# A change to a kernel

A Trainium2 kernel in raw Bass. Each change is traced through the code before it is run; then its result is given, and at the end why.

## The inputs

From the reference program:

~~~python
kernel_name = 'mk_xattn_ffn_d2_seqx_r8_4af31b'
~~~

The reference program's inputs, by name, type and shape:

~~~text
x: float32 [32, 128, 128]
ctx_1024: float32 [32, 120, 128]
L0_xattn_in_proj_weight: float32 [384, 128]
L0_xattn_in_proj_bias: float32 [384]
L0_xattn_out_proj_weight: float32 [128, 128]
L0_xattn_out_proj_bias: float32 [128]
L0_xattn_lambda_q1: float32 [4]
L0_xattn_lambda_k1: float32 [4]
L0_xattn_lambda_q2: float32 [4]
L0_xattn_lambda_k2: float32 [4]
L0_ffn_w_qkv: float32 [128, 384]
L0_ffn_w_o: float32 [128, 128]
L0_ffn_g1: float32 [128]
L0_ffn_b1: float32 [128]
L0_ffn_wg: float32 [128, 8]
L0_ffn_w1: float32 [8, 128, 512]
L0_ffn_bb1: float32 [8, 512]
L0_ffn_w2: float32 [8, 512, 128]
L0_ffn_bb2: float32 [8, 128]
L0_ffn_g2: float32 [128]
L0_ffn_b2: float32 [128]
L1_xattn_Wq: float32 [128, 128]
L1_xattn_bq: float32 [128]
L1_xattn_Wk: float32 [128, 128]
L1_xattn_bk: float32 [128]
L1_xattn_Wv: float32 [128, 128]
L1_xattn_bv: float32 [128]
L1_xattn_Wo: float32 [128, 128]
L1_xattn_bo: float32 [128]
L1_ffn_router_w: float32 [4, 128, 4]
L1_ffn_router_b: float32 [4, 4]
L1_ffn_ln_g: float32 [4, 4, 128]
L1_ffn_ln_b: float32 [4, 4, 128]
L1_ffn_w1: float32 [4, 4, 128, 512]
L1_ffn_b1: float32 [4, 4, 512]
L1_ffn_w2: float32 [4, 4, 512, 128]
L1_ffn_b2: float32 [4, 4, 128]
~~~

## The kernel

This version passes the check below. Parts that the changes do not touch are left out, as marked.

~~~python
from contextlib import ExitStack
import concourse.bass as bass
from concourse import mybir
F32 = mybir.dt.float32
BF16 = mybir.dt.bfloat16
F32R = mybir.dt.float32r
I32 = mybir.dt.int32
ALU = mybir.AluOpType
ACT = mybir.ActivationFunctionType
AX = mybir.AxisListType
P = 128
HEADS = 16
HD = P // HEADS
QUAD = 32
BANK = 512
EPS = 1e-5
LAMBDA_INIT = 0.2
CB = 4
CT = CB * P
NEG = -1.0e30
def after(eng, sem, value):
    if not isinstance(value, int) or value > 0:
        eng.wait_ge(sem, value)
# ... lines 24 to 27 left out
        self.eng, self.sem, self.base, self.n = eng, sem, 0, 0
# ... lines 29 to 46 left out
def attention(nc, env, tag, NB, S, NS, causal, diff, norm, d):
    nb = 1 if diff else 2
    N = NB // nb
    prep, route, merge = d.get("prep"), d.get("route"), d.get("merge")
    JJ = 8 if diff else 4
    SCALE = 1.0 / float(P // NS) ** 0.5
    X, H, ident = env.X, env.H, env.ident
    VW = QUAD
    QW, KW = nb * P, nb * S
    with ExitStack() as ctx:
        def sb(name, shape, dt=F32):
            return ctx.enter_context(nc.sbuf_tensor(f"{tag}_{name}", shape, dt))
        def ps(name, shape):
            return ctx.enter_context(nc.psum_tensor(f"{tag}_{name}", shape, F32))
        sems = []
        def sem(name):
            sems.append(ctx.enter_context(nc.semaphore(f"{tag}_{name}")))
            return sems[-1]
        wT = sb("wT", [P, 4, P])
# ... lines 66 to 73 left out
        shift = sb("shift", [P, 2, NW])
        QK = sb("QK", [P, 3, QW + KW])
# ... lines 76 to 83 stand in the diff
        rec = sb("rec", [P, 2, 16])
        att = sb("att", [P, nb, P])
        attT = sb("attT", [P, QW])
        if causal:
            srcT = sb("srcT", [P, 2, QW])
# ... lines 89 to 92 left out
        else:
            srcT = sb("srcT", [P, 2, QW + KW])
            xn = sb("xn", [P, 2, nb, P])
            cx = sb("cx", [P, 3, nb, P])
# ... lines 97 to 102 stand in the diff
            blank = sb("blank", [P, CT])
        if route:
            R8 = route["rank"].shape[1]
            hT = sb("hT", [P, QW])
# ... lines 107 to 141 left out
        psS = ps("psS", [P, BANK])
        psT = ps("psT", [P, BANK])
# ... lines 144 to 157 left out
        qbd_ready = sem("qbd_ready")
# ... lines 159 to 165 stand in the diff
        e_ready = sem("e_ready")
# ... lines 167 to 175 left out
        dve_chain = sem("dve_chain")
# ... lines 177 to 184 stand in the diff
            lam_exp = sem("lam_exp")
        if norm:
            zn_ready = sem("zn_ready")
        if causal:
# ... lines 189 to 197 left out
        if route:
# ... lines 199 to 203 left out
            lg_ready = sem("lg_ready")
# ... lines 205 to 216 left out
            x_merged = sem("x_merged")
# ... lines 218 to 224 stand in the diff
        def normed(p):
            return [(p + 4, xn_ready)] + ([(p - 2, zn_ready)] if norm else []) + ([(p + 6, zm_ready)] if merge else [])
        def group(n, last):
            for q, slots in enumerate(GROUPS if route else ()):
                if n == slots[-1] or (not last and n in slots):
                    return q
            return None
# ... lines 232 to 241 left out
        def _(sp):
            if diff:
                sp.dma_start(X[:, 0:4, :], d["x"][0:4].rearrange("b t c -> t b c")).then_inc(x_first, 16)
            sp.dma_start(wT[:, :, :], d["w"]).then_inc(w_in, 16)
            if not causal:
                sp.dma_start(qkb[:, :], d["qkb"]).then_inc(w_in, 16)
                sp.dma_start(bv[:, :], d["bv"]).then_inc(w_in, 16)
                sp.dma_start(bo[:, :], d["bo"].partition_broadcast(P)).then_inc(w_in, 16)
# ... lines 250 to 252 left out
            def load_context(n):
                after(sp, src_transposed, n - 2)
                sp.dma_start(cx[0:S, n % 3, :, :],
                             d["ctx"][nb * n:nb * n + nb].rearrange("b s c -> s b c")).then_inc(ctx_in[n % 3], 16)
# ... lines 257 to 267 left out
            def load_part(i):
                m, which = i // 2, i % 2
                after(sp, part_ready, i - 1)
                to = raw[:, i % 2, :]
# ... lines 272 to 314 left out
        def _(pool):
            chain = Chain(pool, pool_chain)
            def split_part(i):
                pool.wait_ge(raw_in[i % 2], 16 * (i // 2 + 1))
                after(pool, part_out[i % 2], 16 * (i // 2))
                src, to = raw[:, i % 2, :], parts[:, i % 2, :, :]
# ... lines 321 to 331 left out
            def gather(n):
                after(pool, y_merged, n - 1)
                for k in range(nb):
                    for c in range(2):
                        b = nb * n + k
                        nc.gpsimd.indirect_dma_start(ya[:, n % 2, k, c, :], None, merge["from"],
                                                     bass.IndirectOffsetOnAxis(ap=env.pos[:, b, c:c + 1], axis=0)
                                                     ).then_inc(y_in[n % 2], 16)
# ... lines 340 to 354 left out
            def add_bias(n):
                pool.wait_ge(xn_ready, n + 1)
                nc.gpsimd.tensor_tensor(X[:, nb * n:nb * n + nb, :], X[:, nb * n:nb * n + nb, :],
                                        bo[:, :].unsqueeze(1).to_broadcast([P, nb, P]), ALU.add).then_inc(bo_added, 1)
# ... lines 359 to 387 left out
            if not causal:
                pool.wait_ge(w_in, 16 * n_w)
            if merge:
                pool.wait_ge(g_in, 16)
            if route:
                pool.wait_ge(b2_in, 16)
            for p in range(FIRST, LAST):
                if has(p + 1):
                    queries(p + 1, 0)
                    queries(p + 1, 1)
                if merge and has(p + 4):
                    merge_add(p + 4)
                if causal and has(p - 4):
# ... lines 401 to 408 stand in the diff
                        if n in slots:
# ... lines 410 to 416 stand in the diff
                if has(p + 2):
# ... lines 418 to 422 left out
        def _(act):
            def source(n):
# ... lines 425 to 427 left out
                nc.scalar.activation(srcT[:, n % 2, :], psS[:, 0:w], ACT.Copy).then_inc(srcT_ready, 1)
            def projections(n):
                act.wait_ge(qk_projected, n + 1)
                after(act, b_full, 8 * (n - 2))
                if causal:
                    nc.scalar.activation(QK[:, n % 3, :], psS[:, 0:QW + KW], ACT.Copy).then_inc(qk_ready, 1)
                    return
                nc.scalar.activation(QK[:, n % 3, QW:QW + KW], psS[:, QW:QW + KW], ACT.Identity, bias=qkb[:, 1:2])
                nc.scalar.activation(QK[:, n % 3, 0:QW], psS[:, 0:QW], ACT.Identity,
                                     bias=qkb[:, 0:1]).then_inc(qk_ready, 1)
            def value_rows(n):
                act.wait_ge(v_projected, n + 1)
                after(act, pv_done, 4 * (n - 2))
                nc.scalar.activation(Va[0:S, n % 3, :, 0:HD], psS[0:S, 0:QW].rearrange("s (h e) -> s h e", e=HD),
# ... lines 442 to 449 stand in the diff
                    act.wait_ge(b_full, 8 * n + 2 * rnd + a + 1)
                    after(act, pv_done, 4 * n + rnd - 1)
                    nc.scalar.activation(E[0:S, 2 * (rnd % 2) + a, :], psB[0:S, a, :], ACT.Exp).then_inc(e_ready, 1)
            def values_out(n, k):
                act.wait_ge(pv_done, 4 * n + 2 * k + 2)
                after(act, back_done, 2 * (n - 1) + k + 1)
                nc.scalar.activation(OTs[:, k, :], psO[:, k, :], ACT.Copy).then_inc(ot_ready, 1)
# ... lines 457 to 459 left out
            def head_norm(n):
                p = n - 4
                act.wait_ge(shift_ready, p - FIRST + 1)
# ... lines 463 to 467 left out
            def tail_norm(n):
                p = n + 2
                act.wait_ge(shift_ready, p - FIRST + 1)
# ... lines 471 to 474 left out
            def merge_norm(n):
                p = n - 6
                act.wait_ge(shift_ready, p - FIRST + 1)
# ... lines 478 to 480 left out
            def route_turned(n):
                act.wait_ge(h_transposed, n + 1)
                after(act, logits_full, n)
                nc.scalar.activation(hT[:, :], psT[:, 0:QW], ACT.Copy).then_inc(hT_ready, 1)
            def route_exp(q):
                act.wait_ge(gap_ready, q + 1)
                after(act, pos_ready, q)
                m = slice(0, nb * len(GROUPS[q]))
                nc.scalar.activation(ew[:, m], gap[:, m], ACT.Exp).then_inc(ew_ready, 1)
            if diff:
# ... lines 491 to 493 left out
            for p in range(FIRST, LAST):
# ... lines 495 to 502 stand in the diff
                    values_out(p - 1, 1)
# ... lines 504 to 509 left out
                if has(p):
# ... lines 511 to 525 stand in the diff
        def _(dve):
            chain = Chain(dve, dve_chain)
            def statistics(p, at, parts, last):
                r = (p - FIRST) % 2
# ... lines 530 to 537 left out
            def head_stats(n):
# ... lines 539 to 543 left out
                statistics(p, HEADN, [X[:, nb * n + k, :] for k in range(nb)], not (merge and has(p + 6)))
            def shifts(p):
                r = p - FIRST
                dve.wait_ge(rstd_ready, r + 1)
# ... lines 548 to 566 stand in the diff
                                               (psT if k else psS)[:, 0:P], ALU.mult, ALU.add).then_inc(nmT_ready, 1)
            def tail_att(n, k):
                O = psO[:, k, :].rearrange("t (n e) -> t n e", e=QUAD)
                done = (2 * n + k) * (2 if diff else 1)
# ... lines 571 to 582 left out
                to = att[:, 0, :].rearrange("t (q j k m) -> t q j k m", q=2, j=2, k=2)[:, :, :, k, :]
# ... lines 584 to 595 left out
            def tail_add(n):
                dve.wait_ge(y_ready, n + 1)
                y = psT[:, 0:QW].rearrange("t (b c) -> t b c", b=nb)
                mine = slice(nb * n, nb * n + nb)
                if causal:
                    dve.wait_ge(xn_ready, n + 1)
# ... lines 602 to 608 stand in the diff
                p = n + 2
                dve.wait_ge(x_done, n + 1)
                apart(nc, env)
                statistics(p, TAILN, [z[:, n % 3, k, :] if causal else X[:, nb * n + k, :] for k in range(nb)],
                           not has(p + 4) and not (merge and has(p + 6)))
            def route_read(n):
# ... lines 615 to 619 left out
                nc.vector.tensor_copy(lg[:, u:u + nb, :], psT[:, o:o + nb * R8].rearrange("t (j e) -> t j e", e=R8)
                                      ).then_inc(lg_ready, 1)
            def route_choice(q, src, top, mine):
                link, tt = chain.link, nc.vector.tensor_tensor
# ... lines 624 to 630 left out
            def route_first(q):
                dve.wait_ge(lg_ready, GROUPS[q][-1] + 1)
                route_choice(q, lg, m1, k1)
            def route_second(q):
# ... lines 635 to 639 left out
                nc.vector.tensor_tensor(gap[:, m], m2[:, m], m1[:, m], ALU.subtract).then_inc(gap_ready, 1)
                after(dve, prefix_full, q)
                nc.vector.tensor_tensor(kb[:, m, :], k1[:, m, :], k2[:, m, :], ALU.add).then_inc(picked, 1)
            def route_count(q):
                link, tt = chain.link, nc.vector.tensor_tensor
# ... lines 645 to 652 left out
            def route_place(q):
                link, tt = chain.link, nc.vector.tensor_tensor
# ... lines 655 to 664 left out
                tt(env.wab[:, 1, mine_all], env.wab[:, 0, mine_all], ew[:, m], ALU.mult).then_inc(pos_ready, 1)
            def merge_first(n):
                dve.wait_ge(y_in[n % 2], 64 * (n // 2 + 1))
                after(dve, x_merged, n - 1)
                for k in range(nb):
                    b = nb * n + k
                    mm = nc.vector.scalar_tensor_tensor(zm[:, n % 2, k, :], ya[:, n % 2, k, 0, :], env.wab[:, 0, b:b + 1], H[:, b, :],
                                                        ALU.mult, ALU.add)
                mm.then_inc(y_first, 1)
            def merge_second(n):
                dve.wait_ge(y_first, n + 1)
                for k in range(nb):
                    b = nb * n + k
                    mm = nc.vector.scalar_tensor_tensor(zm[:, n % 2, k, :], ya[:, n % 2, k, 1, :], env.wab[:, 1, b:b + 1],
                                                        zm[:, n % 2, k, :], ALU.mult, ALU.add)
                mm.then_inc(y_merged, 1)
# ... lines 681 to 687 stand in the diff
            if not causal:
                chain.link(nc.vector.tensor_scalar(qkb[:, 0:1], qkb[:, 0:1], SCALE, None, ALU.mult))
            chain.link(nc.vector.memset(Va[:, :, :, :], 0.0))
            if diff:
# ... lines 692 to 695 left out
                chain.link(nc.vector.tensor_tensor(nlam[:, :], le[:, 1:2], le[:, 0:1], ALU.subtract))
                chain.link(nc.vector.tensor_scalar(nlam[:, :], nlam[:, :], -LAMBDA_INIT, None, ALU.add))
                chain.link(nc.vector.tensor_scalar(bv[:, :], bv[:, :], 1.0 - LAMBDA_INIT, None, ALU.mult))
                chain.link(nc.vector.scalar_tensor_tensor(bv[:, :], bv[:, :], nlam[:, 0:1], bv[:, :],
# ... lines 700 to 708 stand in the diff
                if norm and has(p - 2):
                    tail_stats(p - 2)
                if group(p - 5, True) is not None:
# ... lines 712 to 723 stand in the diff
                    head_max(p + 1, 2)
                if has(p - 1):
                    tail_attT(p - 1)
# ... lines 727 to 741 stand in the diff
        @block.tensor
        def _(pe):
# ... lines 744 to 804 left out
            def scores_shifted(n, rnd):
                k = rnd // 2
                pe.wait_ge(nmT_ready, 2 * n + k + 1)
                for j in range(4):
                    for a in range(2):
# ... lines 810 to 812 left out
                        if j == 3:
                            mm.then_inc(b_full, 1)
# ... lines 815 to 840 left out
            def maxima(n, k):
                pe.wait_ge(m_ready, 2 * n + k + 1)
                if k:
# ... lines 844 to 850 stand in the diff
                    mm = nc.tensor.transpose(psO[:, k, P * q:P * q + P], OTs[:, k, P * q:P * q + P], ident[:, :])
                mm.then_inc(back_done, 1)
            def turn_att(n):
                pe.wait_ge(att_ready, 2 * n + 2)
                after(pe, x_done, n)
                pe.wait_ge(nmT_ready, min(2 * n + 4, 2 * N))
# ... lines 857 to 862 left out
            def route_turn(n):
                if has(n):
                    pe.wait_ge(h_done, n + 1)
                pe.wait_ge(nmT_ready, min(2 * (n + 5), 2 * N))
# ... lines 867 to 885 left out
            def route_logits(n):
# ... lines 887 to 890 left out
                for k in range(nb):
                    mm = nc.tensor.matmul(psT[:, o + R8 * k:o + R8 * k + R8], hT[:, P * k:P * k + P], rw[:, :],
                                          start=True, stop=True)
                mm.then_inc(logits_full, 1)
            def project_out(n):
# ... lines 896 to 904 stand in the diff
            if route:
                pe.wait_ge(r_in, 16 * n_r)
            for p in range(-2, LAST):
# ... lines 908 to 929 left out
                    route_logits(p - 4)
# ... lines 931 to 943 stand in the diff
    X, H, ident = env.X, env.H, env.ident
    post = L == 1
# ... lines 946 to 948 left out
    FT = 4
# ... lines 950 to 957 stand in the diff
        def ps(name, shape):
            return ctx.enter_context(nc.psum_tensor(f"{tag}_{name}", shape, F32))
        sems = []
        def sem(name):
            sems.append(ctx.enter_context(nc.semaphore(f"{tag}_{name}")))
            return sems[-1]
        gd = nc.dram_tensor(f"{tag}_gd", (2, E, CT), F32).ap()
        WB = 1 if post else 2
# ... lines 966 to 971 left out
        xT = sb("xT", [P, CT])
# ... lines 973 to 978 left out
        wk = sb("wk", [P, 2, CB, E])
# ... lines 980 to 982 left out
        gap = sb("gap", [P, CB])
# ... lines 984 to 992 stand in the diff
        yT = sb("yT", [P, 2, CT])
# ... lines 994 to 1006 left out
        psR = ps("psR", [P, FT, BANK])
        psY = ps("psY", [P, 2, BANK])
        psH = ps("psH", [P, BANK])
# ... lines 1010 to 1022 left out
        lg_ready = sem("lg_ready")
# ... lines 1024 to 1031 stand in the diff
        xhi_ready = sem("xhi_ready")
        xlo_ready = sem("xlo_ready")
        r_full = sem("r_full")
        h_ready = sem("h_ready")
        hlo_ready = sem("hlo_ready")
# ... lines 1037 to 1054 left out
        def head(n):
            return 0 < n < K
# ... lines 1057 to 1061 left out
        def _(sp):
            def load_expert(m):
                after(sp, w_ready, 2 * (m - 1))
                if not post:
                    after(sp, b1_ready, m - 1)
                sp.dma_start(raw[:, m % 2, W1, :], d["w1"][m]).then_inc(raw_in[m % 2], 16)
# ... lines 1068 to 1075 stand in the diff
                after(sp, yg_ready, g - 2)
                sp.dma_start(gs[:, g % 3, :], gd[n % 2, e].partition_broadcast(P)).then_inc(gs_in[g % 3], 16)
# ... lines 1078 to 1113 left out
        def _(pool):
            chain = Chain(pool, pool_chain)
            link = chain.link
            tt = nc.gpsimd.tensor_tensor
# ... lines 1118 to 1127 left out
            def normalize(n):
                rstds(n)
                after(pool, xh_transposed, n)
                link(tt(z[:, :, :], H[:, mine(n), :], mv[:, :, 0:1].to_broadcast([P, CB, P]), ALU.subtract))
                tt(z[:, :, :], z[:, :, :], rstd[:, :].unsqueeze(2).to_broadcast([P, CB, P]),
# ... lines 1133 to 1145 stand in the diff
                if e > 1:
                    pool.wait_ge(y_summed, k * (E - 1) + e - 1)
                tt(yT[:, k % 2, :], yT[:, k % 2, :], yg[:, e % 2, :], ALU.add).then_inc(y_summed, 1)
            def split_expert(m, which):
                l, e = m // E, m % E
                src, to = raw[:, m % 2, which, :], ws[:, l % 2, e, which, :, :]
# ... lines 1152 to 1157 left out
                tt(to[:, HI, :], src, env.zero[:, 0:1].to_broadcast([P, FT * P]), ALU.add).then_inc(w_high, 1)
                pool.wait_ge(w_high, 2 * m + which + 1)
                tt(to[:, LO, :], src, to[:, HI, :], ALU.subtract).then_inc(w_ready, 1)
            def affine(k):
# ... lines 1162 to 1164 left out
                tt(X[:, mine(k), :], X[:, mine(k), :], z[:, :, :], ALU.add).then_inc(x_out, 1)
            def residual(k):
                pool.wait_ge(z_read, k + 1)
                tt(X[:, mine(k), :], X[:, mine(k), :], H[:, mine(k), :], ALU.add).then_inc(x_out, 1)
# ... lines 1169 to 1201 left out
        def _(act):
            def head_x(n):
                act.wait_ge(x_transposed, n + 1)
                after(act, logits_full, n)
                nc.scalar.activation(xT[:, :], psH[:, :], ACT.Copy).then_inc(xT_ready, 1)
# ... lines 1207 to 1209 left out
            def high_part(n, bank):
                after(act, r_full, FT * E * (n - 1))
                nc.scalar.activation(xe[:, n % 2, HI, :], bank[:, :], ACT.Copy).then_inc(xhi_ready, 1)
# ... lines 1213 to 1218 left out
            def gelus(g, f):
                l, e = g // (E * NCH), g % E
# ... lines 1221 to 1230 stand in the diff
            act.wait_ge(c_in, 16 * n_c)
# ... lines 1232 to 1254 left out
        def _(dve):
# ... lines 1256 to 1261 left out
            def split_weights(m):
# ... lines 1263 to 1265 left out
                for which, src in ((W1, raw[:, m % 2, W1, :] if post else wt[:, :]), (W2, raw[:, m % 2, W2, :])):
                    nc.vector.tensor_copy(ws[:, 0, m, which, HI, :], src).then_inc(w_high, 1)
                    dve.wait_ge(w_high, 2 * m + which + 1)
                    nc.vector.tensor_tensor(ws[:, 0, m, which, LO, :], src, ws[:, 0, m, which, HI, :],
                                            ALU.subtract).then_inc(w_ready, 1)
# ... lines 1271 to 1282 left out
            def head_low(n):
                dve.wait_ge(xhi_ready, n + 1)
                bank = psH if post else psZ
                nc.vector.tensor_tensor(xe[:, n % 2, LO, :], bank[:, :], xe[:, n % 2, HI, :],
                                        ALU.subtract).then_inc(xlo_ready, 1)
            def head_logits(n):
                dve.wait_ge(logits_full, n + 1)
                full = psH[:, 0:CB * E].rearrange("t (j e) -> t j e", e=E)
                if post:
                    nc.vector.tensor_copy(lg[:, :, :], full).then_inc(lg_ready, 1)
                else:
                    l = layer(n)
                    nc.vector.tensor_tensor(lg[:, :, :], full,
                                            rb[:, l * E:l * E + E].unsqueeze(1).to_broadcast([P, CB, E]),
                                            ALU.add).then_inc(lg_ready, 1)
            def route_pick(n):
                dve.wait_ge(lg_ready, n + 1)
                after(dve, comb_ready, n)
                for src, top, mask in ((lg, m1, k1), (l2, m2, k2)):
# ... lines 1302 to 1306 left out
                    link(nc.vector.tensor_tensor(t1[:, :, :], t1[:, :, :], row(rank[:, :]), ALU.mult))
# ... lines 1308 to 1320 stand in the diff
                at = layer(k) * E + e
# ... lines 1322 to 1327 left out
                to = yg[:, e % 2, :] if e else yT[:, k % 2, :]
# ... lines 1329 to 1356 left out
            if not post:
                whole_bias(0, psH)
            head_low(0)
# ... lines 1360 to 1368 stand in the diff
                for e in range(E):
# ... lines 1370 to 1375 left out
                    if e == 2 and head(n) and post:
                        head_low(n)
# ... lines 1378 to 1387 stand in the diff
                    if e == 0 and head(n) and not post:
# ... lines 1389 to 1404 left out
                finish_norm(K - 1)
# ... lines 1406 to 1412 stand in the diff
            def head_logits(n):
# ... lines 1414 to 1422 left out
            def head_xh(n):
                pe.wait_ge(xh_ready, n + 1)
                after(pe, z_read, n - 1)
# ... lines 1426 to 1436 stand in the diff
                for f in range(FT):
                    mm = nc.tensor.matmul(bank[:, f:f + 1], raw[:, m % 2, W1, P * f:P * f + P], lnb[:, m:m + 1],
# ... lines 1439 to 1444 left out
            def step(g):
# ... lines 1446 to 1453 left out
                if g > 0:
                    i = g - 1
                    ko, eo = i // E, i % E
# ... lines 1457 to 1463 stand in the diff
                        if f == 0:
                            after(pe, yg_ready, i - 1)
                        pe.wait_ge(hlo_ready, FT * i + f + 1)
# ... lines 1467 to 1485 left out
            if not post:
                pe.wait_ge(xT_ready, 1)
                bias_fold(0, psH)
# ... lines 1489 to 1497 stand in the diff
                n = k + 1
                for e in range(E):
                    g = k * E + e
# ... lines 1501 to 1508 stand in the diff
                    if e == 0 and head(n):
                        head_x(n)
                    if e == AT["logits"] and head(n):
# ... lines 1512 to 1519 stand in the diff
                        bias_fold(folded(k) - 1, psZ)
            step(G)
# ... lines 1522 to 1524 left out
def experts(nc, env, tag, E, T, d):
    ident = env.ident
    FT = 4
    HI, LO = 0, 1
    WB, XB = 4, 3
# ... lines 1530 to 1532 left out
    with ExitStack() as ctx:
        def sb(name, shape, dt=F32):
            return ctx.enter_context(nc.sbuf_tensor(f"{tag}_{name}", shape, dt))
        def ps(name, shape):
            return ctx.enter_context(nc.psum_tensor(f"{tag}_{name}", shape, F32))
        sems = []
        def sem(name):
            sems.append(ctx.enter_context(nc.semaphore(f"{tag}_{name}")))
            return sems[-1]
# ... lines 1542 to 1544 left out
        h32 = sb("h32", [P, FT, CT])
        hp = sb("hp", [P, 2, 2, FT, CT], F32R)
# ... lines 1547 to 1557 left out
        psR = ps("psR", [P, FT, BANK])
# ... lines 1559 to 1568 left out
        h_ready = sem("h_ready")
        hlo_ready = sem("hlo_ready")
# ... lines 1571 to 1609 left out
        def _(act):
# ... lines 1611 to 1614 left out
            def gelus(t, f):
                bias = ws[:, t % WB, 4 * BANK + f:4 * BANK + f + 1].bitcast(F32)
# ... lines 1617 to 1620 left out
                nc.scalar.activation(hp[:, t % 2, HI, f, :], psR[:, f, :], ACT.Gelu_apprx_tanh,
                                     bias=bias).then_inc(h_ready, 1)
# ... lines 1623 to 1629 left out
        def _(dve):
            chain = Chain(dve, dve_chain)
            link, tt = chain.link, nc.vector.tensor_tensor
# ... lines 1633 to 1681 left out
        def _(pe):
# ... lines 1683 to 1700 left out
            def step(t):
# ... lines 1702 to 1705 left out
                for f in range(FT):
# ... lines 1707 to 1711 left out
                    if t > 0:
# ... lines 1713 to 1716 left out
                        pe.wait_ge(hlo_ready, FT * i + f + 1)
# ... lines 1718 to 1731 left out
def build(nc, a, NB, S):
    with ExitStack() as ctx:
        env = Env()
        env.NB = NB
# ... lines 1736 to 1741 stand in the diff
        env.minus_half = ctx.enter_context(nc.sbuf_tensor("minus_half", [P, 1], F32))
        E8 = a["c_rank8"].shape[1]
        T8 = 2 * NB // CB + E8 - 1
        env.pos = ctx.enter_context(nc.sbuf_tensor("pos", [P, NB, 2], I32))
        env.wab = ctx.enter_context(nc.sbuf_tensor("wab", [P, 2, NB], F32))
        env.base = ctx.enter_context(nc.sbuf_tensor("base", [P, E8], F32))
        env.lay = ctx.enter_context(nc.sbuf_tensor("lay", [P, 2 * E8 + E8 * E8 + T8], F32))
        env.scattered = ctx.enter_context(nc.semaphore("scattered"))
        blocks = NB // CB * E8 + T8 - 2 * NB // CB
        rows = nc.dram_tensor("rows", (blocks, P, CT), F32).ap()
        parts8 = nc.dram_tensor("parts8", (E8, P, 4 * BANK + 8), F32).ap()
        const_in = ctx.enter_context(nc.semaphore("const_in"))
        with nc.Block() as block:
# ... lines 1755 to 1764 stand in the diff
            wide, x=a["x"], ctx=a["ctx"], w=a["xa0_w"], qkb=a["xa0_qkb"], bv=a["xa0_bv"], bo=a["xa0_bo"],
            lam=[a[f"lam{n}"] for n in range(4)], prep=dict(w1=a["m0_w1"], w2=a["m0_w2"], bias=a["m0_bias"], to=parts8,
                                                            rows=rows)))
        attention(nc, env, "sa", NB, P, HEADS, True, False, True, dict(
            narrow, sel=a["c_selw"], w=a["sa_w"], cm=a["c_cm"], part_of=a["c_part_of"], gb=a["sa_gb"],
            route=dict(rw=a["m0_rw"], rank=a["c_rank8"], tri=a["c_tri"], base=a["c_base8"], b2=a["m0_b2"], lay=a["c_lay8"],
                       to=rows.rearrange("b p (j c) -> (b p j) c", c=P))))
        experts(nc, env, "m0", E8, T8, dict(rows=rows, w=parts8))
        attention(nc, env, "xa1", NB, S, HEADS, False, False, True, dict(
            narrow, ctx=a["ctx"], w=a["xa1_w"], qkb=a["xa1_qkb"], bv=a["xa1_bv"], bo=a["xa1_bo"],
            merge={"g": a["m0_g"], "from": rows.rearrange("b p (j c) -> (b p j) c", c=P)}))
        mixture(nc, env, "m1", a["c_rank4"].shape[1], a["m1_b2"].shape[1] // a["c_rank4"].shape[1], dict(
            {n: a[f"m1_{n}"] for n in ("w1", "w2", "b1", "b2", "rw", "lng", "lnb", "rb")},
            rank=a["c_rank4"], out=a["out"]))
# ... lines 1779 to 1785 stand in the diff
        dims = P // ns
        heads = ((r(P) % QUAD) // dims)[:, None] == r(QUAD // dims)[None, :]
        rest = -((r(P) % QUAD) // 4 == 1).astype("float32")
        c[f"mask{ns}"] = NP.concatenate([heads, rest[:, None]], 1).astype("float32")
# ... lines 1790 to 1805 left out
def kernel(**inputs):
# ... lines 1807 to 1812 left out
    S = i["ctx_1024"].shape[1]
# ... lines 1814 to 1848 left out
~~~

## The check

Each version is built for the chip and then run in the instruction-level simulator with its race detector on. The run must end, and the outputs must be finite and agree with the reference within bounds. A version can fail by a data race, a semaphore race, a deadlock, NaN or inf, wrong values, a read of memory that it has not written, or a refusal by the build. The simulator fills memory that was never written with NaN and refuses most reads of bytes that still belong to an earlier tile. The race detector takes semaphore waits and drains, with what follows from them, as order. Queue order serves between TensorE's matmuls and transposes, except in the row-tile case below; on another engine it does not order a compute instruction's write after an earlier compute instruction's read, whatever the distance. It also counts as data races, when nothing orders them, two engines on one PSUM bank and 32-partition quadrant, reads included; two matmuls from different row tiles of one tiling mode into one bank and quadrant; and two Pool instructions in which different Q7 cores both read or both write the same 16 partitions, the cores being counted from each operand's start partition. A wait on an engine's compute instruction covers its earlier compute instructions. Most reads of SBUF or PSUM bytes last written under another tensor's name are refused, padding included.

## Change 1, to the kernel above

~~~diff
--- before.py
+++ after.py
@@ -76,8 +76,11 @@
         Va = sb("Va", [P, 3, nb * HEADS, VW])
         Kbd = sb("Kbd", [P, 2, 2, 4, S])
         Qbd = sb("Qbd", [P, 2, 2, 4, P])
-        M = sb("M", [P, 2, P])
-        hiT = sb("hiT", [P, 2, P], BF16)
+        M = sb("M", [P, 2, 16 if diff else P])
+        if diff:
+            nM = sb("nM", [P, 2, P], BF16)
+        else:
+            hiT = sb("hiT", [P, 2, P], BF16)
         nMT = sb("nMT", [P, 2, P], BF16)
         E = sb("E", [P, 4, 4 * P])
         OTs = sb("OTs", [P, 2, BANK])
@@ -97,6 +100,8 @@
             qkb = sb("qkb", [P, 2])
             bv = sb("bv", [P, 1])
             bo = sb("bo", [P, P])
+            if not diff:
+                one = sb("one", [1, P])
         if prep:
             raw = sb("raw", [P, 2, BANK])
             parts = sb("parts", [P, 2, 2, BANK], F32R)
@@ -159,7 +164,10 @@
         a_full = sem("a_full")
         a_free = sem("a_free")
         m_ready = sem("m_ready")
-        hiT_ready = sem("hiT_ready")
+        if diff:
+            m_high = sem("m_high")
+        else:
+            hiT_ready = sem("hiT_ready")
         m_transposed = sem("m_transposed")
         nmT_ready = sem("nmT_ready")
         b_full = sem("b_full")
@@ -177,8 +185,8 @@
         pool_chain = sem("pool_chain")
         if not causal:
             ctx_in = [sem("ctx_in0"), sem("ctx_in1"), sem("ctx_in2")]
+        if diff:
             bo_added = sem("bo_added")
-        if diff:
             x_first = sem("x_first")
             x_rest = sem("x_rest")
             lam_dots = sem("lam_dots")
@@ -218,7 +226,7 @@
         n_w = 1 + (0 if causal else 3) + (4 if diff else 0)
         n_c = 2 + (3 if causal else 0)
         n_r = 5
-        FIRST = -6 if merge else -4
+        FIRST = -7 if merge else -4
         LAST = N + (7 if route else 3 if norm else 2)
         def has(n):
             return 0 <= n < N
@@ -401,8 +409,8 @@
                     tail_affine(p - 4)
                 if p > FIRST and norms(p - 1):
                     rstds(p - 1)
-                if merge and has(p + 6):
-                    gather(p + 6)
+                if merge and has(p + 7):
+                    gather(p + 7)
                 if route:
                     for q, slots in enumerate(GROUPS):
                         n = p - 6 - slots[-1] + slots[0]
@@ -410,7 +418,7 @@
                             scatter(n)
                 if prep and 0 <= p < 2 * prep["w1"].shape[0]:
                     split_part(p)
-                if not causal and has(p + 2):
+                if diff and has(p + 2):
                     add_bias(p + 2)
                 if route and has(p + 2):
                     add_b2(p + 2)
@@ -442,8 +450,12 @@
                                      ACT.Copy).then_inc(v_ready, 1)
             def maxima(n, k):
                 act.wait_ge(m_transposed, 2 * n + k + 1)
+                bank = psT if k else psS
+                if diff:
+                    after(act, b_full, 8 * (n - 1) + 4 * k + 4)
+                    nc.scalar.activation(nMT[:, k, :], bank[:, 0:P], ACT.Copy).then_inc(nmT_ready, 1)
+                    return
                 after(act, nmT_ready, 2 * (n - 1) + k + 1)
-                bank = psT if k else psS
                 nc.scalar.activation(hiT[:, k, :], bank[:, 0:P], ACT.Copy).then_inc(hiT_ready, 1)
             def exps(n, rnd):
                 for a in range(2):
@@ -495,8 +507,6 @@
                 if has(p):
                     exps(p, 0)
                     maxima(p, 1)
-                if group(p - 5, True) is not None:
-                    route_exp(group(p - 5, True))
                 if has(p + 2):
                     source(p + 2)
                 if has(p - 1):
@@ -511,15 +521,19 @@
                     exps(p, 2)
                 if has(p + 2):
                     value_rows(p + 2)
+                if group(p - 5, True) is not None:
+                    route_exp(group(p - 5, True))
                 if has(p):
                     values_out(p, 0)
                     exps(p, 3)
-                if has(p + 1):
+                if has(p + 1) and not diff:
                     maxima(p + 1, 0)
                 if has(p + 3):
                     head_norm(p + 3)
                 if merge and has(p + 5):
                     merge_norm(p + 5)
+                if has(p + 1) and diff:
+                    maxima(p + 1, 0)
                 if norm and has(p - 3):
                     tail_norm(p - 3)
         @block.vector
@@ -548,19 +562,30 @@
                 nc.vector.scalar_tensor_tensor(shift[:, r % 2, :], mv[:, r % 2, :, 0], -1.0, rstd[:, r % 2, :],
                                                ALU.mult, ALU.mult).then_inc(shift_ready, 1)
             def head_max(n, rnd):
-                if rnd % 2 == 0:
+                if rnd % 2 == 0 and not diff:
                     after(dve, m_transposed, 2 * (n - 1) + rnd // 2 + 1)
+                step = 4 if diff else QUAD
                 for a in range(2):
                     r, _ = rows(n, rnd, 0, a)
                     dve.wait_ge(a_full, 8 * n + 2 * rnd + a + 1)
-                    nc.vector.tensor_reduce(M[:, rnd // 2, QUAD * r:QUAD * r + 4],
+                    nc.vector.tensor_reduce(M[:, rnd // 2, step * r:step * r + 4],
                                             psA[:, a, 0:4 * S].rearrange("t (j s) -> t j s", j=4),
                                             AX.X, ALU.max, negate=True).then_inc(a_free, 1)
-                if rnd % 2:
+                if rnd % 2 and not diff:
                     m4 = M[:, rnd // 2, :].rearrange("t (r d j) -> t r d j", r=4, j=4)
                     dve.wait_ge(a_free, 8 * n + 2 * rnd + 2)
                     nc.vector.tensor_reduce(m4[:, :, 1, :], m4[:, :, 0, :].unsqueeze(3), AX.X, ALU.max).then_inc(m_ready, 1)
             def head_split(n, k):
+                if diff:
+                    to = nM[:, k, :].rearrange("t (r c) -> t r c", c=QUAD)
+                    m4 = M[:, k, :].rearrange("t (r j) -> t r j", j=4)
+                    dve.wait_ge(a_free, 8 * n + 4 * k + 4)
+                    after(dve, m_transposed, 2 * (n - 1) + k + 1)
+                    nc.vector.tensor_tensor(to[:, :, 0:4], m4, env.zero[:, 0:1].unsqueeze(2).to_broadcast([P, 4, 4]),
+                                            ALU.add).then_inc(m_high, 1)
+                    dve.wait_ge(m_high, 2 * n + k + 1)
+                    nc.vector.tensor_tensor(to[:, :, 4:8], m4, to[:, :, 0:4], ALU.subtract).then_inc(m_ready, 1)
+                    return
                 dve.wait_ge(hiT_ready, 2 * n + k + 1)
                 after(dve, b_full, 8 * (n - 1) + 4 * k + 4)
                 nc.vector.scalar_tensor_tensor(nMT[:, k, :], hiT[:, k, :], mask[:, JJ:JJ + 1],
@@ -602,7 +627,8 @@
                     after(dve, h_done, n - 2)
                     base, to = H[:, mine, :], z[:, n % 3, :, :]
                 else:
-                    dve.wait_ge(bo_added, n + 1)
+                    if diff:
+                        dve.wait_ge(bo_added, n + 1)
                     base = to = X[:, mine, :]
                 nc.vector.tensor_tensor(to, base, y, ALU.add).then_inc(x_done, 1)
             def tail_stats(n):
@@ -681,7 +707,9 @@
                 dve.wait_ge(y_merged, n + 1)
                 apart(nc, env)
                 statistics(n - 6, MERGEN, [zm[:, n % 2, k, :] for k in range(nb)], True)
-            nc.vector.memset(M[:, :, :], 0.0)
+            if not causal and not diff:
+                nc.vector.memset(one[:, :], 1.0)
+            nc.vector.memset(nM[:, :, :] if diff else M[:, :, :], 0.0)
             chain.link(nc.vector.memset(mv[:, :, :, :], 1.0))
             dve.wait_ge(w_in, 16 * n_w)
             chain.link(nc.vector.tensor_scalar(wT[:, 0, :], wT[:, 0, :], SCALE, None, ALU.mult))
@@ -700,9 +728,11 @@
                                                           ALU.mult, ALU.add))
             nc.vector.memset(Va[:, :, :, HD:HD + 1], 1.0).then_inc(setup_done, 1)
             for p in range(FIRST, LAST):
+                if diff and has(p - 2):
+                    tail_add(p - 2)
                 if has(p + 1):
                     head_max(p + 1, 0)
-                if has(p):
+                if has(p) and not diff:
                     head_split(p, 1)
                 if has(p - 1):
                     tail_att(p - 1, 0)
@@ -712,12 +742,16 @@
                     route_second(group(p - 5, True))
                 if has(p + 1):
                     head_max(p + 1, 1)
+                    if diff:
+                        head_split(p + 1, 0)
                 if p > FIRST and norms(p - 1):
                     shifts(p - 1)
                 if has(p + 4):
                     head_stats(p + 4)
                 if has(p - 1):
                     tail_att(p - 1, 1)
+                if merge and has(p + 6):
+                    merge_first(p + 6)
                 if group(p - 5, True) is not None:
                     route_count(group(p - 5, True))
                 if has(p + 1):
@@ -727,15 +761,13 @@
                 if route and has(p - 4):
                     route_read(p - 4)
                 if merge and has(p + 6):
-                    merge_first(p + 6)
+                    merge_second(p + 6)
                 if has(p + 1):
                     head_max(p + 1, 3)
-                    head_split(p + 1, 0)
-                if merge and has(p + 6):
-                    merge_second(p + 6)
+                    head_split(p + 1, 1 if diff else 0)
                 if group(p - 5, True) is not None:
                     route_place(group(p - 5, True))
-                if has(p - 1):
+                if not diff and has(p - 1):
                     tail_add(p - 1)
                 if group(p - 4, True) is not None:
                     route_first(group(p - 4, True))
@@ -844,7 +876,11 @@
                     after(pe, x_done, n - 1)
                 else:
                     pe.wait_ge(v_ready, min(n + 2, N))
-                nc.tensor.transpose((psT if k else psS)[:, 0:P], M[:, k, :], ident[:, :]).then_inc(m_transposed, 1)
+                bank = (psT if k else psS)[:, 0:P]
+                if diff:
+                    nc.tensor.matmul(bank, nM[:, k, :], env.identb[:, :], start=True, stop=True).then_inc(m_transposed, 1)
+                else:
+                    nc.tensor.transpose(bank, M[:, k, :], ident[:, :]).then_inc(m_transposed, 1)
             def back(n, k):
                 pe.wait_ge(ot_ready, 2 * n + k + 1)
                 for q in range(4):
@@ -896,9 +932,13 @@
                 pe.wait_ge(attT_ready, n + 1)
                 if route:
                     after(pe, lg_ready, n - 2)
+                biased = not causal and not diff
+                if biased:
+                    nc.tensor.matmul(psT[:, 0:QW].rearrange("t (k c) -> t k c", c=P), one[:, :],
+                                     bo[0:1, :].unsqueeze(1).to_broadcast([1, nb, P]), start=True, stop=False)
                 for k in range(nb):
-                    mm = nc.tensor.matmul(psT[:, P * k:P * k + P], attT[:, P * k:P * k + P], wT[:, 3, :], start=True,
-                                          stop=True)
+                    mm = nc.tensor.matmul(psT[:, P * k:P * k + P], attT[:, P * k:P * k + P], wT[:, 3, :],
+                                          start=not biased, stop=True)
                 mm.then_inc(y_ready, 1)
             pe.wait_ge(c_in, 16 * n_c)
             pe.wait_ge(setup_done, 1)
@@ -931,13 +971,15 @@
                 if has(p - 1):
                     turn_att(p - 1)
                 bunch(p, 3)
-                if has(p + 1):
+                if has(p + 1) and not diff:
                     maxima(p + 1, 0)
                 if has(p):
                     values(p, 2)
                     back(p, 0)
                 if has(p - 1):
                     project_out(p - 1)
+                if has(p + 1) and diff:
+                    maxima(p + 1, 0)
         stage.close()
         clear(nc, sems)
 def mixture(nc, env, tag, E, L, d):
@@ -950,8 +992,8 @@
     HI, LO = 0, 1
     W1, W2 = 0, 1
     GELU = ACT.Gelu_apprx_tanh if post else ACT.Gelu
-    AT = (dict(xT=1, logits=2, pick=3, tanh=4, weigh=5, turn=6, gates=7) if post else
-          dict(xT=1, logits=1, pick=2, tanh=3, weigh=3, turn=3, gates=0))
+    AT = (dict(xT=1, logits=2, pick=3, tanh=4, weigh=5) if post else
+          dict(xT=1, logits=1, pick=2, tanh=3, weigh=3))
     with ExitStack() as ctx:
         def sb(name, shape, dt=F32):
             return ctx.enter_context(nc.sbuf_tensor(f"{tag}_{name}", shape, dt))
@@ -984,9 +1026,7 @@
         th = sb("th", [P, CB])
         wa = sb("wa", [P, CB])
         wb = sb("wb", [P, CB])
-        comb = sb("comb", [P, CB, E])
-        gT = sb("gT", [E, 2, CT])
-        h32 = sb("h32", [P, FT, CT])
+        comb = sb("comb", [P, E, CB])
         hp = sb("hp", [P, 2, 2, FT, CT], F32R)
         gs = sb("gs", [P, 3, CT])
         yg = sb("yg", [P, 2, CT])
@@ -1024,8 +1064,6 @@
         gap_ready = sem("gap_ready")
         tanh_ready = sem("tanh_ready")
         comb_ready = sem("comb_ready")
-        g_transposed = sem("g_transposed")
-        gT_ready = sem("gT_ready")
         gd_written = sem("gd_written")
         gs_in = [sem("gs_in0"), sem("gs_in1"), sem("gs_in2")]
         xh_transposed = sem("xh_transposed")
@@ -1068,8 +1106,9 @@
                 sp.dma_start(raw[:, m % 2, W2, :].rearrange("p (t m) -> p t m", t=FT),
                              d["w2"][m].rearrange("(t p) m -> p t m", p=P)).then_inc(raw_in[m % 2], 16)
             def gates_out(n):
-                sp.wait_ge(gT_ready, n + 1)
-                sp.dma_start(gd[n % 2], gT[:, n % 2, :]).then_inc(gd_written, 16)
+                sp.wait_ge(comb_ready, n + 1)
+                sp.dma_start(gd[n % 2].rearrange("e (j p) -> p (e j)", p=P), comb[:, :, :].rearrange("p e j -> p (e j)"),
+                             allow_slow_non_contiguous=True).then_inc(gd_written, 16)
             def gate_in(n, e):
                 g = n * E + e
                 sp.wait_ge(gd_written, 16 * (n + 1))
@@ -1133,13 +1172,13 @@
                    ALU.mult).then_inc(xh_ready, 1)
             def route_weigh(n):
                 pool.wait_ge(tanh_ready, n + 1)
-                after(pool, g_transposed, n)
+                after(pool, gd_written, 16 * n)
                 ts = nc.gpsimd.tensor_scalar
                 link(ts(wa[:, :], th[:, :], 0.5, 0.5, ALU.mult, ALU.add))
                 link(ts(wb[:, :], th[:, :], -0.5, 0.5, ALU.mult, ALU.add))
                 link(tt(wk[:, 0, :, :], k1[:, :, :], col(wa[:, :]), ALU.mult))
                 link(tt(wk[:, 1, :, :], k2[:, :, :], col(wb[:, :]), ALU.mult))
-                tt(comb[:, :, :], wk[:, 0, :, :], wk[:, 1, :, :], ALU.add).then_inc(comb_ready, 1)
+                tt(comb[:, :, :].rearrange("p e j -> p j e"), wk[:, 0, :, :], wk[:, 1, :, :], ALU.add).then_inc(comb_ready, 1)
             def add_expert(g):
                 k, e = g // E, g % E
                 pool.wait_ge(yg_ready, g + 1)
@@ -1221,10 +1260,9 @@
                 at = (l * E + e) * FT + f
                 bias = b1[:, at:at + 1] if post else b1f[:, at:at + 1]
                 act.wait_ge(r_full, FT * g + f + 1)
-                after(act, hlo_ready, FT * (g - 1) + f + 1)
-                nc.scalar.activation(h32[:, f, :], psR[:, f, :], GELU, bias=bias)
                 after(act, expert_done, g - 1)
-                nc.scalar.activation(hp[:, g % 2, HI, f, :], psR[:, f, :], GELU, bias=bias).then_inc(h_ready, 1)
+                nc.scalar.activation(hp[:, g % 2, HI, f, :], psR[:, f, :], GELU, bias=bias)
+                nc.scalar.activation(psR[:, f, :], psR[:, f, :], GELU, bias=bias).then_inc(h_ready, 1)
             head_x(0)
             if not post:
                 head_xh(0)
@@ -1308,13 +1346,9 @@
                     link(nc.vector.tensor_reduce(r1[:, :], t1[:, :, :], AX.X, ALU.max))
                     link(nc.vector.tensor_tensor(mask[:, :, :], t1[:, :, :], col(r1[:, :]), ALU.is_equal))
                 nc.vector.tensor_tensor(gap[:, :], m1[:, :], m2[:, :], ALU.subtract).then_inc(gap_ready, 1)
-            def head_gT(n):
-                dve.wait_ge(g_transposed, n + 1)
-                after(dve, gd_written, 16 * (n - 1))
-                nc.vector.tensor_copy(gT[:, n % 2, :], psH[0:E, :]).then_inc(gT_ready, 1)
             def hidden_low(g, f):
                 dve.wait_ge(h_ready, FT * g + f + 1)
-                nc.vector.tensor_tensor(hp[:, g % 2, LO, f, :], h32[:, f, :], hp[:, g % 2, HI, f, :],
+                nc.vector.tensor_tensor(hp[:, g % 2, LO, f, :], psR[:, f, :], hp[:, g % 2, HI, f, :],
                                         ALU.subtract).then_inc(hlo_ready, 1)
             def weigh_expert(g):
                 k, e = g // E, g % E
@@ -1360,9 +1394,7 @@
             head_logits(0)
             route_pick(0)
             split_weights(1)
-            if post:
-                head_gT(0)
-            else:
+            if not post:
                 whole_bias(1, psZ)
             for k in range(K):
                 n = k + 1
@@ -1378,10 +1410,6 @@
                     if e == AT["pick"] and head(n):
                         head_logits(n)
                         route_pick(n)
-                    if g == 0 and not post:
-                        head_gT(0)
-                    if e == AT["gates"] and (head(n) if post else head(k)):
-                        head_gT(n if post else k)
                     hidden_low(g, 1)
                     if e == 3 and head(n) and not post:
                         head_low(n)
@@ -1406,7 +1434,7 @@
         @block.tensor
         def _(pe):
             def head_x(n):
-                after(pe, gT_ready, n)
+                after(pe, lg_ready, n)
                 for j in range(CB):
                     mm = nc.tensor.transpose(psH[:, P * j:P * j + P], H[:, CB * (n % NCH) + j, :], ident[:, :])
                 mm.then_inc(x_transposed, 1)
@@ -1426,11 +1454,6 @@
                 for j in range(CB):
                     mm = nc.tensor.transpose(psZ[:, P * j:P * j + P], z[:, j, :], ident[:, :])
                 mm.then_inc(xh_transposed, 1)
-            def head_gates(n):
-                pe.wait_ge(comb_ready, n + 1)
-                for j in range(CB):
-                    mm = nc.tensor.transpose(psH[0:E, P * j:P * j + P], comb[:, j, :], ident[:, :])
-                mm.then_inc(g_transposed, 1)
             def bias_fold(m, bank):
                 pe.wait_ge(raw_in[m % 2], 32 * (m // 2 + 1))
                 after(pe, b1_ready, m)
@@ -1457,7 +1480,7 @@
                     lo = layer(ko)
                 for f in range(FT):
                     if g < G:
-                        after(pe, h_ready, FT * (g - 1) + f + 1)
+                        after(pe, hlo_ready, FT * (g - 1) + f + 1)
                         three_passes(psR[:, f, :], lambda part: ws[:, l % 2, e, W1, part, P * f:P * f + P],
                                      lambda part: xe[:, k % 2, part, :], True, True).then_inc(r_full, 1)
                     if g > 0:
@@ -1489,9 +1512,7 @@
                 pe.wait_ge(b1_ready, 1)
             head_logits(0)
             pe.wait_ge(lg_ready, 1)
-            if post:
-                head_gates(0)
-            else:
+            if not post:
                 pe.wait_ge(xlo_ready, 1)
                 bias_fold(1, psZ)
             for k in range(K):
@@ -1501,8 +1522,6 @@
                     step(g)
                     if not post and g in (0, 1):
                         bias_fold(g + 2, psZ)
-                    if not post and g == 0:
-                        head_gates(0)
                     if e == 2 and head(n) and not post:
                         pe.wait_ge(b1_ready, E)
                         head_xh(n)
@@ -1512,8 +1531,6 @@
                         head_logits(n)
                     if e == 1 and k > 0:
                         back(k - 1)
-                    if e == AT["turn"] and head(n):
-                        head_gates(n)
                     if e == 3 and prepares(k):
                         pe.wait_ge(xlo_ready, n + 1)
                         pe.wait_ge(xhi_ready, n + 1)
@@ -1736,6 +1753,7 @@
         env.X = ctx.enter_context(nc.sbuf_tensor("X", [P, NB, P], F32))
         env.H = ctx.enter_context(nc.sbuf_tensor("H", [P, NB, P], F32))
         env.ident = ctx.enter_context(nc.sbuf_tensor("ident", [P, P], F32))
+        env.identb = ctx.enter_context(nc.sbuf_tensor("identb", [P, P], BF16))
         env.scratch = ctx.enter_context(nc.sbuf_tensor("scratch", [P, 1], F32))
         env.eps = ctx.enter_context(nc.sbuf_tensor("eps", [P, 1], F32))
         env.zero = ctx.enter_context(nc.sbuf_tensor("zero", [P, 1], F32))
@@ -1755,10 +1773,11 @@
             @block.sync
             def _(sp):
                 sp.dma_start(env.ident[:, :], a["c_ident"]).then_inc(const_in, 16)
+                sp.dma_start(env.identb[:, :], a["c_identb"]).then_inc(const_in, 16)
                 sp.dma_start(env.minus_half[:, :], a["c_minus_half"]).then_inc(const_in, 16)
                 sp.dma_start(env.eps[:, :], a["c_eps"]).then_inc(const_in, 16)
                 sp.dma_start(env.zero[:, :], a["c_zero"]).then_inc(const_in, 16)
-                sp.wait_ge(const_in, 64)
+                sp.wait_ge(const_in, 80)
         wide = dict(mask=a["c_mask32"], sel=a["c_sel"])
         narrow = dict(mask=a["c_mask16"], sel=a["c_sel"])
         attention(nc, env, "xa0", NB, S, 2 * HEADS, False, True, False, dict(
@@ -1779,7 +1798,7 @@
 def constants(NP, NB, S):
     bf = mybir.dt.np(BF16)
     r = NP.arange
-    c = {"ident": NP.eye(P, dtype="float32"),
+    c = {"ident": NP.eye(P, dtype="float32"), "identb": NP.eye(P).astype(bf),
          "eps": NP.full((P, 1), EPS, "float32"), "minus_half": NP.full((P, 1), -0.5, "float32"),
          "zero": NP.zeros((P, 1), "float32")}
     for ns in (32, 16):
~~~

### Trace

1. Hunks, in order.
- Buffers: with `diff`, `M` shrinks to [P,2,16] and `nM` (BF16) replaces `hiT`. Non-diff, non-causal stages get `one` [1,P].
- Semaphores: `m_high` replaces `hiT_ready` under `diff`; `bo_added` becomes diff-only.
- `FIRST` goes from -6 to -7 with `merge`. Pool calls `gather(p + 7)`, and `add_bias` is diff-only.
- ACT: `maxima` copies straight to `nMT` under `diff`; `maxima(p + 1, 0)` moves to later in the trip; `route_exp` moves.
- DVE: `head_max` and `head_split` get diff forms. `tail_add` moves a trip later under `diff`. `merge_first` and `merge_second` move within the trip.
- PE: `maxima` becomes a bf16 matmul with `identb`. `project_out` adds a bias matmul in the non-causal, non-diff case.
- mixture: `gT`, `h32`, `head_gT` and `head_gates` go. `comb` becomes [P,E,CB] and is sent straight to `gd`. The second gelu writes `psR` in place, `hidden_low` reads `psR`, and PE waits on `hlo_ready`.
- build: `identb`, with `const_in` 64 to 80.

2. `M`/`nM` in xa0. `head_max(n, 0..3)` writes `M[:, rnd // 2, 4*r : 4*r+4]` for r = 0..3 if rows are distinct (`rows` is left out), so all 16 columns are filled. `head_split(n,0)` waits `a_free` at 8n+4, and `head_split(n,1)` at 8n+8, matching two increments per round.
Can the next `head_max(n+1,0)` overwrite `M[:,0]` before the second subtract of `head_split(n,0)` has read it? In between, `head_split(n,1)` waits `m_high` at 2n+2. That wait is on a later DVE instruction, so it covers the earlier reads. For `M[:,1]`, `head_split(n+1,0)` waits `m_high` at 2n+3 before `head_max(n+1,2)`. Both close.

3. `nM` columns 8..31 of each group come from the memset, which the following linked memset of `mv` covers. The reuse of `nM` waits `m_transposed` at 2(n-1)+k+1. The matmul has bf16 stationary and moving operands and an fp32 PSUM output of 128 columns, which is legal. `identb` is loaded under its own name, and the five DMAs of 16 give the 80 waited for.

4. Order of xa0's trips. PE issues `maxima(p+1,0)` at the end of trip p and needs `m_ready` 2p+3, from `head_split(p+1,0)` in DVE trip p. ACT's copy is also late in trip p, and its `b_full` wait 8p+4 belongs to the first two score rounds of n = p.
DVE's `tail_add(p-2)` opens trip p and needs `project_out(p-2)`, in PE trip p-1. `turn_att(p-1)` waits `x_done` p-1, which is that `tail_add(p-2)`. The last trip is N+1 (`LAST = N + 2`), giving `tail_add(N-1)`. No cycle appears.

5. Bias matmul in xa1. `one` is memset before `setup_done`, which PE waits for. `bo` arrives under `w_in`, which DVE waited for before raising `setup_done`. The first matmul has `start=True` over all QW = 256 columns, and the two later ones have `start=False` and are meant to add. The sum is meant to be `att @ w + bo`, as `add_bias` gave. With `bo_added` gone for this stage, its only printed wait is now under `if diff`. The `bo_added` part closes.

6. `FIRST = -7` in xa1. What else counts from `FIRST`? `statistics` and `shifts` use it, as do the ACT waits:
`dve.wait_ge(rstd_ready, r + 1)` with `r = p - FIRST`, and `act.wait_ge(shift_ready, p - FIRST + 1)` in `merge_norm`, with `p = n - 6`.
At -6, the first normalised slot was p = -6 (`p + 6 = 0`), so r = 0 and the wait was 1. The other stages agree: `FIRST = -4`, and the first head has p + 4 = 0.
Now slot -7 exists with p+4 = -3, p-2 = -9, p+6 = -1: none passes `has`. No statistics are made for slot -7, since `merge_second(0)`, which ends in `statistics(n - 6, ...)`, runs in DVE trip -6. Yet slot -6 now has r = 1.

7. DVE by hand.
- Trip -7: nothing passes the guards; Pool only issues `gather(0)`.
- Trip -6: `merge_first(0)`, then `merge_second(0)` with the statistics of slot -6.
- Trip -5: `shifts(-6)` waits `rstd_ready >= 2`. It stands before `merge_first(1)` and `merge_second(1)` in that trip.

Pool in trip -5 runs `rstds(-6)`. If nothing was made for slot -7, `rstd_ready` reaches 1. The second increment needs `rstds(-5)`, in Pool trip -4. Its input is the statistics of slot -5, which `merge_second(1)` writes in DVE trip -5, behind the blocked `shifts(-6)`. Pool needs DVE, and DVE needs Pool.

8. The bodies of `norms` and `rstds` are left out. If `norms(-7)` is true instead, DVE trip -6 calls `shifts(-7)`, which waits `rstd_ready >= 1`. Pool trip -6 calls `rstds(-7)`; a wait of that function on a first statistics count would be met only by `merge_second(0)`, later in the same DVE trip. That is also a cycle. Only an `rstds` that runs without waiting for statistics would escape. `rstds` has to read `mv` written by DVE, so that reading is unlikely. The suspicion stands as a hang.

9. Mixture gates. `comb` [P,E,CB] flattens to p, (e j). On the DRAM side the strides are e 512 and j 128, with j counting 4, so `(e j)` merges to stride 128. `gates_out` waits `comb_ready`, and the next `route_weigh(n)` waits `gd_written` at 16n before rewriting `comb`. `head_x` now waits `lg_ready`, the last remaining read of `psH`. These close.

10. Mixture gelu:
`nc.scalar.activation(hp[:, g % 2, HI, f, :], psR[:, f, :], GELU, bias=bias)`
`nc.scalar.activation(psR[:, f, :], psR[:, f, :], GELU, bias=bias).then_inc(h_ready, 1)`
The first reads `psR[:, f]` and the second writes it, both on ACT with no wait between. The check says queue order outside TensorE does not order a write after an earlier read. That is a data race by the detector's rule. The Trainium skill's PSUM page permits ScalarE fp32 writes there, so legality is not the trouble. The remaining handover holds: `hidden_low` waits `h_ready`, and PE waits `hlo_ready` before refilling the bank.

11. Weighing. Two faults stand. The off-by-one of `FIRST` blocks xa1 in its second active trip, on every schedule that the printed counts allow. The in-place gelu race lies in m1, which runs after xa1, so execution would not reach it. The forecast is a hang in xa1 at `shifts(-6)`; if an unseen line in `rstds` filled slot -7, the gelu race would be the failure instead.

Verdict before the run: it deadlocks (chance of passing: 4 in 100).

### Result

The version deadlocked.

~~~text
DeadlockException: Deadlock detected!
simulate(): machine quiescent with 61 timeline(s) still parked — deadlock:
  core 0 I-18431: parked on SemWait { wait: SyncWait { sync_type: semaphore, id: 229, ant_name: Some("xa1_src_transposed"), wait_mode: sem_ge_imm, wait_value: Some(1), wait_reg: None }, receive_overhead_ns: 0 }
  core 0 I-18486: parked on SemWait { wait: SyncWait { sync_type: semaphore, id: 225, ant_name: Some("xa1_stats_ready"), wait_mode: sem_ge_imm, wait_value: Some(2), wait_reg: None }, receive_overhead_ns: 8 }
  core 0 I-19095: parked on SemWait { wait: SyncWait { sync_type: semaphore, id: 227, ant_name: Some("xa1_shift_ready"), wait_mode: sem_ge_imm, wait_value: Some(2), wait_reg: None }, receive_overhead_ns: 8 }
[cut]
~~~

## Why change 1 failed

Another version passed the same check. Against the failing version:

~~~diff
--- before.py
+++ after.py
@@ -226,7 +226,7 @@
         n_w = 1 + (0 if causal else 3) + (4 if diff else 0)
         n_c = 2 + (3 if causal else 0)
         n_r = 5
-        FIRST = -7 if merge else -4
+        FIRST = -6 if merge else -4
         LAST = N + (7 if route else 3 if norm else 2)
         def has(n):
             return 0 <= n < N
@@ -399,6 +399,8 @@
                 pool.wait_ge(g_in, 16)
             if route:
                 pool.wait_ge(b2_in, 16)
+            if merge:
+                gather(0)
             for p in range(FIRST, LAST):
                 if has(p + 1):
                     queries(p + 1, 0)
@@ -933,10 +935,9 @@
                 if route:
                     after(pe, lg_ready, n - 2)
                 biased = not causal and not diff
-                if biased:
-                    nc.tensor.matmul(psT[:, 0:QW].rearrange("t (k c) -> t k c", c=P), one[:, :],
-                                     bo[0:1, :].unsqueeze(1).to_broadcast([1, nb, P]), start=True, stop=False)
                 for k in range(nb):
+                    if biased:
+                        nc.tensor.matmul(psT[:, P * k:P * k + P], one[:, :], bo[0:1, :], start=True, stop=False)
                     mm = nc.tensor.matmul(psT[:, P * k:P * k + P], attT[:, P * k:P * k + P], wT[:, 3, :],
                                           start=not biased, stop=True)
                 mm.then_inc(y_ready, 1)
~~~

The stage `xa1` deadlocks through a slot count that no longer matches the increments. With `FIRST = -7`, the first slot with statistics, -6, gets `r = p - FIRST` = 1, so its waits ask for 2. In trip -7 no printed statistics call passes its guard: `has(p + 6)` is `has(-1)` and `has(p + 4)` is `has(-3)`. The first statistics come from `merge_second(0)` in DVE trip -6 and, by the semaphore's name (the body of `statistics` is left out), raise `xa1_stats_ready` to 1.

I-18486 is parked on `xa1_stats_ready` at 2; it is likely Pool's `rstds(-6)`, whose body is left out. I-19095 is parked on `xa1_shift_ready` at 2, likely `merge_norm(0)`: -6 + 7 + 1 = 2. DVE's `shifts(-6)` needs `rstd_ready` at 2 in trip -5, ahead of `merge_second(1)`, which would supply the second statistics. Pool and DVE wait on each other. The `xa1_src_transposed` wait is likely downstream.

`FIRST = -6` cures it: slot -6 asks for 1 again. `gather(0)` before the loop is its companion, since `gather(p + 7)` then begins with `gather(1)`. The bias matmul issued per `k` in `project_out` also differs, but it stands behind `attT_ready`, in trips that the blocked DVE never reaches, so it plays no part in this deadlock.

The deciding rule is the code's wait arithmetic. A chip would hang too: engines synchronise only through semaphores, and the skill's hang page names unsatisfiable waits as a cause of hangs.

The trace in hindsight. The forecast was right, and by the real cause: step 6 found the off-by-one and step 7 the cycle.

Step 7, "`rstd_ready` reaches 1", is false on the likely reading: Pool is itself parked at `xa1_stats_ready` 2, so slot -6 never raises `rstd_ready` and it stays at 0. "The second increment needs `rstds(-5)`" stands, but even the first is missing.

Step 8 rested on left-out `norms` and `rstds`. A true `norms(-7)` would block DVE before `merge_second(0)`, with Pool expected to wait for 1; the message's 2 speaks for false.

Step 10, "That is a data race by the detector's rule", is not borne out: the passing version keeps both gelu lines and no race was reported. No printed wait separates them; why it passes is not shown. Step 11's "Two faults stand" falls with it: of its two, only the count from `FIRST` is shown to be a fault.

To carry over. When a change moves a loop's first trip earlier for a prefetch, recompute every wait and slot index counted from that start, and check that the added trip makes the increment they now expect.
